# A change to a kernel

A Trainium2 kernel in raw Bass. Each change is traced through the code before it is run; then its result is given, and at the end why.

## The inputs

From the reference program:

~~~python
kernel_name = 'mk_seq_postln_d1_jaxref_r8_1f2560'
_drawn_inputs = setup_inputs
def setup_inputs(seed: int=0):
    np.random.seed(seed)
    _w = jnp.asarray
    def _L0_attn_setup():
        import jax, jax.numpy as jnp
        import numpy as np
        import math
        NUM_HEADS = 16
        key = jax.random.key(seed)
        ks = jax.random.split(key, 5)
        B, S, D = (2, 256, 256)
        scale = 1.0 / math.sqrt(D)
        return {'x': jax.random.normal(ks[0], (B, S, D), dtype=jnp.float32), 'Wq': jax.random.normal(ks[1], (D, D), dtype=jnp.float32) * scale, 'Wk': jax.random.normal(ks[2], (D, D), dtype=jnp.float32) * scale, 'Wv': jax.random.normal(ks[3], (D, D), dtype=jnp.float32) * scale, 'Wp': jax.random.normal(ks[4], (D, D), dtype=jnp.float32) * scale}
    _L0_attn_in = _L0_attn_setup()
    def _L0_ffn_setup():
        import jax, jax.numpy as jnp
        import numpy as np
        H, I, E, K = (256, 96, 8, 2)
        NUM_LOADED = 8
        key = jax.random.key(seed)
        ks = jax.random.split(key, 5)
        scale = 0.02
        return {'hidden_states': jax.random.normal(ks[0], (2, 128, H), dtype=jnp.float32), 'router_w': jax.random.normal(ks[1], (E, H), dtype=jnp.float32) * scale, 'gate_w': jax.random.normal(ks[2], (E, I, H), dtype=jnp.float32) * scale, 'up_w': jax.random.normal(ks[3], (E, I, H), dtype=jnp.float32) * scale, 'down_w': jax.random.normal(ks[4], (E, H, I), dtype=jnp.float32) * scale}
    _L0_ffn_in = _L0_ffn_setup()
    _d = {'L0_attn_x': _L0_attn_in['x'], 'L0_attn_Wq': _L0_attn_in['Wq'], 'L0_attn_Wk': _L0_attn_in['Wk'], 'L0_attn_Wv': _L0_attn_in['Wv'], 'L0_attn_Wp': _L0_attn_in['Wp'], 'L0_ffn_router_w': _L0_ffn_in['router_w'], 'L0_ffn_gate_w': _L0_ffn_in['gate_w'], 'L0_ffn_up_w': _L0_ffn_in['up_w'], 'L0_ffn_down_w': _L0_ffn_in['down_w']}
    _x0 = _d['L0_attn_x']
    _d['L0_attn_x'] = jax.random.normal(jax.random.fold_in(jax.random.key(seed), 1), (2, 512, 256), dtype=_x0.dtype)
    del _x0
    return _d
def setup_inputs(seed=0):
    import zlib
    import numpy as np
    out = dict(_drawn_inputs(seed))
    spreads = {}
    factors = {'L0_ffn_router_w': 8.0,
     'L0_ffn_gate_w': 7.777,
     'L0_ffn_up_w': 7.713,
     'L0_ffn_down_w': 7.692}
    for name, (base, spread) in spreads.items():
        noise = np.random.default_rng([zlib.crc32(name.encode()), seed]).standard_normal(out[name].shape)
        drawn = base * np.exp(spread * noise) if base else spread * noise
        out[name] = jnp.asarray(drawn.astype(out[name].dtype))
    for name, factor in factors.items():
        out[name] = (out[name] * factor).astype(out[name].dtype)
    return out
~~~

## The kernel

This version passes the check below. Parts that the changes do not touch are left out, as marked.

~~~python
from contextlib import ExitStack
import concourse.bass as bass
from concourse import mybir
F32 = mybir.dt.float32
F32R = mybir.dt.float32r
BF16 = mybir.dt.bfloat16
U32 = mybir.dt.uint32
ALU = mybir.AluOpType
ACT = mybir.ActivationFunctionType
AX = mybir.AxisListType
P = 128
B, S, D = 2, 512, 256
H, HD = 16, 16
KC = D // P
NT = S // P
QH = 4
NQ = H // QH
G = B * NQ
E, I = 8, 96
EI = E * I
FC = EI // P
# ... lines 22 to 86 stand in the diff
    for n, line in enumerate(["L L GU SG CB1 L GT HL1 L DN0",
                              "GU SG L L CB2 GT HL2 DN1",
                              "L L GU SG CB3 GT HL3 DN2",
# ... lines 90 to 96 left out
        for word in line.split():
# ... lines 98 to 100 left out
            plan += links[0:1] if not step else [(step, batch, 0)] if step in ("YS", "YR", "LN2") else [(step, *m)]
            if word == "L":
                links.pop(0)
# ... lines 104 to 113 stand in the diff
        def sb(name, shape, dt=F32):
            return ctx.enter_context(nc.sbuf_tensor(name, shape, dt))
        def sem(name):
            return ctx.enter_context(nc.semaphore(name))
# ... lines 118 to 120 left out
        gu_raw = early[:, 0:KC * 2 * EI].rearrange("p (k n) -> p k n", k=KC)
        wp = sb("wp", [P, KC, D])
        wd_raw = sb("wd_raw", [P, FC, D])
        wr_raw = sb("wr_raw", [P, KC, E])
        wr = sb("wr", [P, KC, 2 * E], F32R)
        x = sb("x", [P, B * NT, D])
        qk = [sb(f"qk{b}", [P, 4, KC, S], F32R) for b in range(B)]
# ... lines 128 to 140 stand in the diff
        silu_g = temps[:, 0:2 * S].rearrange("p (r n) -> p r n", r=2)
        gated = temps[:, 2 * S:5 * S].rearrange("p (r n) -> p r n", r=3)
        hidden = temps[:, 5 * S:7 * S].rearrange("p (r n) -> p r n", r=2)
# ... lines 144 to 150 stand in the diff
        mv = sb("mv", [P, 2 * B * NT, 2])
        var_eps = sb("var_eps", [P, 2 * B * NT])
        rstd = sb("rstd", [P, 2 * B * NT])
# ... lines 154 to 163 left out
        c1 = sb("c1", [P, NT, E])
        coef = sb("coef", [P, NT, E])
        coefhl = sb("coefhl", [P, NT, 2 * E])
# ... lines 167 to 189 stand in the diff
        proj = sem("proj")
        qk_hi = sem("qk_hi")
# ... lines 192 to 200 stand in the diff
        nm_lo = sem("nm_lo_done")
        nm_in = [sem("nm_in_hi"), sem("nm_in_lo")]
        s2 = sem("s2")
        exp_done = sem("exp_done")
        masked = sem("masked")
        pv = sem("pv")
        ot_copied = sem("ot_copied")
        m_full = sem("m_full")
# ... lines 209 to 231 left out
        hid_lo = sem("hid_lo")
        down = sem("down")
        stored = sem("stored")
# ... lines 235 to 241 stand in the diff
        @block.sync
        def _(sp):
            for k in range(KC):
# ... lines 245 to 288 stand in the diff
                        sp.dma_start(out_d[:, t:t + 2, :], x[:, t:t + 2, :]).then_inc(stored, 16)
            sp.wait_ge(stored, 16 * B * NT // 2)
        @block.gpsimd
        def _(pool):
            made = 0
            def make(ins):
                nonlocal made
                made += 1
# ... lines 297 to 312 stand in the diff
            make(nc.gpsimd.memset(minus_half[:, :], -0.5))
            for e in range(E):
                make(nc.gpsimd.memset(iota_e[:, e:e + 1], float(e)))
            make(nc.gpsimd.memset(spread[:, :], 0.0))
            for n in range(2):
                v = spread[:, :].rearrange("p (e i) -> p e i", e=E)
                make(nc.gpsimd.affine_select(out=v, in_=v, compare_op=ALU.not_equal, fill=1.0, base=-E * n,
                                             pattern=[[-1, E], [0, I]], channel_multiplier=1))
            make(nc.gpsimd.tensor_copy(spread_r[:, :], spread[:, :]))
            make(nc.gpsimd.tensor_copy(ident_r[:, :], ident[:, :]))
            pool.wait_ge(ld_wr, 16)
# ... lines 324 to 327 left out
            def then(ins):
                nonlocal own
                own += 1
# ... lines 331 to 346 stand in the diff
                                            ALU.subtract).then_inc(gu_split, 1)
                if step == "WL":
                    pool.wait_ge(wd_hi_done, u + 1)
                    nc.gpsimd.tensor_tensor(wd_hl[:, 1, u, :], wd_raw[:, u, :], wd_hl[:, 0, u, :].bitcast(F32),
                                            ALU.subtract).then_inc(wd_split, 1)
                if step == "RS" or step == "YS":
                    first = NT * g if step == "RS" else NT * (B + g)
# ... lines 354 to 361 left out
        def _(act):
            act.dma_start(wqkv[:, 1], wqkv_d[:, 1]).then_inc(ld_w[1], 16)
            act.dma_start(wqkv[:, 0], wqkv_d[:, 0]).then_inc(ld_w[0], 16)
            for step, g, u in PLAN:
# ... lines 366 to 372 stand in the diff
                    nc.scalar.copy(vv[:, t:t + 2, :, 0:HD],
                                   src[:, :].rearrange("p (t h d) -> p t h d", t=2, h=H)).then_inc(v_done, 1)
                    if (step, g, u) in LATE:
# ... lines 376 to 408 stand in the diff
                        act.wait_ge(m_full, MISC["OT", g - 2, 0] + 1)
                    nc.scalar.copy(ot[:, g % 2, :], pv_bank[:, :]).then_inc(ot_copied, 1)
                elif step == "OTR":
                    act.wait_ge(m_full, MISC[step, g, u] + 1)
                    if g == 0 and u == 0:
                        act.wait_ge(consts, CONSTS_ALL)
                    nc.scalar.copy(attnT[:, u, :], misc[:, :]).then_inc(m_read, 1)
                elif step == "XT":
                    act.wait_ge(m_full, MISC[step, g, u] + 1)
                    nc.scalar.copy(x1T[:, 0, g, u, :], misc[:, :]).then_inc(x1T_hi, 1)
                elif step == "RL":
                    act.wait_ge(m_full, MISC[step, g, u] + 1)
                    nc.scalar.copy(lgT[:, :], misc[0:2 * E, :]).then_inc(m_read, 1)
                elif step == "RW":
                    act.wait_ge(gap_done, g + 1)
                    nc.scalar.activation(th[:, :], gap[:, :], ACT.Tanh, scale=0.5).then_inc(th_done, 1)
                elif step == "SG":
                    n = FC * g + u
                    act.wait_ge(gate, n + 1)
                    if n == 0:
                        act.wait_ge(gu_split, PIECES)
# ... lines 430 to 432 left out
                elif step == "CB":
# ... lines 434 to 437 left out
                    nc.scalar.copy(h_hl[:, n % 3, 0, :], hidden[:, n % 2, :]).then_inc(hid_hi, 1)
        @block.vector
        def _(dve):
# ... lines 441 to 453 left out
            def norm_apply(n, src):
                dve.wait_ge(rstd_done, n // 2 + 1)
                for i in range(n, n + 2):
                    last = nc.vector.tensor_scalar(x[:, i % (B * NT), :], src[i - n], mv[:, i, 0:1], rstd[:, i:i + 1],
                                                   ALU.subtract, ALU.mult)
                last.then_inc(ln_done, 1)
            def y_tiles(g, m):
# ... lines 461 to 497 stand in the diff
                    dve.wait_ge(nm_lo, g + 1)
                    dve.sem_inc(m_read, 1)
                elif step == "OT":
                    m = misc[:, :].rearrange("p (t h c) -> p t h c", t=NT, h=QH)
                    dve.wait_ge(m_full, MISC[step, g, u] + 1)
                    if g == NQ:
                        dve.wait_ge(m_full, MISC["OTR", 0, 1] + 1)
# ... lines 505 to 509 left out
                    dve.wait_ge(attn_done, g + 1)
                    dve.sem_inc(m_read, 1)
                elif step == "Y":
# ... lines 513 to 518 stand in the diff
                    dve.wait_ge(m_read, MISC[step, g, u] + 1)
                    norm_stats(t, [x[:, t, :], x[:, t + 1, :]])
# ... lines 521 to 523 left out
                elif step == "YS":
                    for m in range(2):
                        dve.wait_ge(down, 2 * (FC * g + FC - 1) + m + 1)
# ... lines 527 to 534 left out
                elif step == "XT":
                    dve.wait_ge(x1T_hi, KC * g + u + 1)
                    nc.vector.tensor_tensor(x1T[:, 1, g, u, :], misc[:, :], x1T[:, 0, g, u, :].bitcast(F32),
                                            ALU.subtract).then_inc(x1T_done, 1)
                    dve.wait_ge(x1T_done, KC * g + u + 1)
                    dve.sem_inc(m_read, 1)
                elif step == "RT":
                    m = misc[:, 0:NT * 2 * E].rearrange("p (t n) -> p t n", t=NT)
                    dve.wait_ge(m_full, MISC[step, g, u] + 1)
                    then(nc.vector.tensor_copy(lg2[:, :, :], m[:, :, E:2 * E]))
                    nc.vector.tensor_tensor(lg[:, :, :], m[:, :, 0:E], lg2[:, :, :], ALU.add).then_inc(m_read, 1)
                    dve.wait_ge(m_read, MISC[step, g, u] + 1)
# ... lines 547 to 572 left out
                elif step == "RC":
                    dve.wait_ge(m_full, MISC[step, g, u] + 1)
                    nc.vector.tensor_copy(coefT[:, g, :], misc[0:2 * E, :]).then_inc(coefT_done, 1)
# ... lines 576 to 591 left out
                elif step == "HL":
                    n = FC * g + u
                    dve.wait_ge(hid_hi, n + 1)
                    nc.vector.tensor_tensor(h_hl[:, n % 3, 1, :], hidden[:, n % 2, :], h_hl[:, n % 3, 0, :].bitcast(F32),
                                            ALU.subtract).then_inc(hid_lo, 1)
        @block.tensor
        def _(pe):
            def misc_free(step):
                if step in chain(1) and step != ("OTR", 1, 0):
# ... lines 601 to 609 stand in the diff
                    if g == 0 and (step == "PROJ" and u < 2 or step == "V" and u == 0):
                        pe.wait_ge(ld_w[1 - u % 2 if step == "PROJ" else 2], 16)
                    if step == "PROJ" and g == 1 and u == 0:
# ... lines 613 to 624 stand in the diff
                    if step == "PROJ":
                        c = u // 2
                        for k in range(KC):
# ... lines 628 to 631 left out
                    else:
                        for m in range(2):
                            t = g * NT + 2 * u + m
                            for k in range(KC):
                                last = nc.tensor.matmul(dst[:, m * D:m * D + D], xT[:, k, t * P:t * P + P],
# ... lines 637 to 692 stand in the diff
                    pe.wait_ge(ot_copied, g + 1)
                    for t in range(NT):
                        last = nc.tensor.transpose(misc[:, t * P:t * P + P], ot[:, g % 2, t * P:t * P + P], ident[:, :])
                    last.then_inc(m_full, 1)
                elif step == "OTR":
                    misc_free((step, g, u))
                    pe.wait_ge(attn_done, NQ * (g + 1))
                    for t in range(NT):
                        last = nc.tensor.transpose(misc[:, t * P:t * P + P], attn[:, t, u * P:u * P + P], ident[:, :])
                    last.then_inc(m_full, 1)
                elif step == "Y":
                    misc_free((step, g, u))
                    pe.wait_ge(m_read, MISC["OTR", g, 1] + 1)
                    pe.wait_ge(ld_wp, 16)
# ... lines 707 to 711 left out
                    last.then_inc(m_full, 1)
                elif step == "XT":
# ... lines 714 to 717 left out
                    last.then_inc(m_full, 1)
                elif step == "RL":
                    misc_free((step, g, u))
                    pe.wait_ge(x1T_done, KC * (g + 1))
                    pe.wait_ge(consts, CONSTS_ALL)
# ... lines 723 to 726 left out
                    last.then_inc(m_full, 1)
                elif step == "RT":
                    misc_free((step, g, u))
                    pe.wait_ge(m_read, MISC["RL", g, 0] + 1)
# ... lines 731 to 733 left out
                    last.then_inc(m_full, 1)
                elif step == "RC":
# ... lines 736 to 739 left out
                    last.then_inc(m_full, 1)
                elif step == "GU":
                    n = FC * g + u
# ... lines 743 to 748 stand in the diff
                        if done is gate and n >= 2:
                            pe.wait_ge(gated_done, n - 1)
                        if done is up and n >= 1:
# ... lines 752 to 757 left out
                elif step == "CB":
                    n = FC * g + u
                    if n == 0:
                        pe.wait_ge(exp_done, NU * G)
# ... lines 762 to 767 left out
                elif step == "YR":
                    for t in range(NT):
                        for k in range(KC):
                            for part in (1, 0):
                                col = t % 2 * D + k * P
                                nc.tensor.matmul(y_bank[g][t // 2][:, col:col + P], x1T[:, part, g, k, t * P:t * P + P],
                                                 ident_r[:, :], start=False, stop=False, skip_group_check=True)
                elif step == "DN":
# ... lines 776 to 778 left out
                    if n == 0:
                        pe.wait_ge(wd_split, FC)
                        pe.wait_ge(exp_done, NU * G)
                    if n == FC:
                        pe.wait_ge(m_read, len(MISC))
# ... lines 784 to 791 left out
def kernel(L0_attn_x, L0_attn_Wq, L0_attn_Wk, L0_attn_Wv, L0_attn_Wp, L0_ffn_router_w, L0_ffn_gate_w, L0_ffn_up_w, L0_ffn_down_w):
    import numpy as np
    import concourse.bacc as bacc
    from concourse.bass_utils import run_bass_kernel_spmd
# ... lines 796 to 802 stand in the diff
    arrays = {
        "xT": rows(x.T), "x": rows(x),
        "wqkv": np.ascontiguousarray(np.stack([rows(by_group(wq)), rows(by_group(wk)), rows(wv.T)], axis=1)),
# ... lines 806 to 815 left out
~~~

## The check

Each version is built for the chip and then run in the instruction-level simulator with its race detector on. The run must end, and the outputs must be finite and agree with the reference within bounds. A version can fail by a data race, a semaphore race, a deadlock, NaN or inf, wrong values, a read of memory that it has not written, or a refusal by the build. The simulator fills memory that was never written with NaN and refuses most reads of bytes that still belong to an earlier tile.

## Change 1, to the kernel above

~~~diff
--- before.py
+++ after.py
@@ -22,65 +22,68 @@
 EPS = 1e-5
 SCALE = HD ** -0.5
 MASKED = -1e30
-PARTS = ((0, 1, 0), (2, 2, 3))
-MAXROW = 96
-SLOT = [0, 1, 2, 3, 0, 1, 2, 0]
-SLOTS = 4
-FILLS = [SLOT[:g + 1].count(SLOT[g]) for g in range(G)]
-SEG = [0, 512, 896, 1152]
+HALF = P // 2
+HI_ROWS = 3 * HD
+ROWS = HI_ROWS + 2
+CHUNKS = B * KC
+FILL_OF = [0, 1, 2, 2, 3, 4, 5, 5]
 PTW = 1280
 VW = 32
-UNITS1 = [(3, [h]) for h in range(4)] + [(2, [h]) for h in range(4)] + [(1, [0, 1]), (1, [2, 3]), (0, [0, 1, 2, 3])]
-UNITS2 = [(3 - t, hs) for t, hs in UNITS1]
+UNITS1 = [(0, ((3, 0),)), (1, ((3, 0),)), (0, ((2, 0), (0, 384))), (1, ((2, 0), (0, 384))), (None, ((1, 0),))]
+UNITS2 = [(0, ((0, 0),)), (1, ((0, 0),)), (0, ((1, 0), (3, 384))), (1, ((1, 0), (3, 384))), (None, ((2, 0),))]
 NU = len(UNITS1)
-MASK_MADE = 2
-IDENT_MADE = 4
-SLOT_MADE = [0, 5, 6, 7]
-CONSTS = 9
+PT_AT = [0, 0, 512, 512, 1024]
+SEG = [0, 512, 1024, 896]
+PV_ORDER = [0, 1, 3, 2]
+MASKS = {1: [0], 3: [512, 896], 4: [1024]}
+MASK_MADE = 3
+IDENT_MADE = 5
+ONES_MADE = 6
+CONSTS = ONES_MADE + CHUNKS - 1 + 2
 CONSTS_ALL = CONSTS + E + 8
 WARM = 7
-MASK_AFTER = [4, 8, 10, 11]
 PIECES = KC * 2 * EI // D
-PV_UNITS = [2, 4, 6, 8]
-LEAD = NU + 8
+GU_LOADS = 4
+LEAD = 9
 def chain(b):
     return [("OTR", b, 0), ("OTR", b, 1), ("Y", b, 0), ("Y", b, 1), ("RS", b, 0), ("LN1", b, 0), ("XT", b, 0), ("XT", b, 1),
             ("RL", b, 0), ("RT", b, 0), ("RW", b, 0), ("RC", b, 0)]
 def make_plan():
-    plan = [(step, 0, n) for n in range(4) for step in ("PROJ", "PL")] + [("V", 0, 0)]
-    projections = {2: ("V", 0, 1), 5: ("PROJ", 1, 0), 6: ("PL", 1, 0), 9: ("PROJ", 1, 1), 11: ("PL", 1, 1),
-                   14: ("PROJ", 1, 2), 16: ("PL", 1, 2), LEAD + 2: ("PROJ", 1, 3), LEAD + 3: ("PL", 1, 3),
-                   LEAD + 9: ("V", 1, 0), LEAD + 20: ("V", 1, 1)}
-    links = dict(zip([(5, 2), (5, 4), (5, 6), (5, 7), (5, 8), (6, 0), (6, 3), (6, 6), (6, 9), (7, 0), (7, 1), (7, 4)], chain(0)))
-    split_from, first_expert = (5, 5), (7, 2)
+    plan = [(step, 0, n) for n in range(4) for step in ("PROJ", "PL")] + [("V", 0, 0), ("V", 0, 1)]
+    projections = {4: ("PROJ", 1, 0), 5: ("PL", 1, 0), 6: ("PROJ", 1, 1), 7: ("PL", 1, 1), 11: ("PROJ", 1, 2), 12: ("PL", 1, 2),
+                   13: ("PROJ", 1, 3), 14: ("PL", 1, 3), 16: ("V", 1, 0), 18: ("V", 1, 1)}
+    links = {(5, 0): 1, (5, 1): 2, (5, 2): 3, (5, 3): 5, (6, 0): 7, (6, 1): 8, (6, 2): 9, (6, 3): 10, (6, 4): 11, (7, 0): 12}
+    to_do = chain(0)
     for s in range(G * NU + LEAD):
         if s < G * NU:
             plan.append(("S1", s // NU, s % NU))
         if s in projections:
             plan.append(projections[s])
-        if NU < s < (G + 1) * NU and s % NU in (2, 3):
-            plan.append(("NM" if s % NU == 2 else "NL", s // NU - 1, 0))
         if s >= LEAD:
             g, u = divmod(s - LEAD, NU)
             plan.append(("S2", g, u))
-            if g >= 1 and u in PV_UNITS:
-                plan.append(("PV", g - 1, PV_UNITS.index(u)))
-            if g >= 1 and u == 8:
+            if u == 4:
+                plan.append(("PV", g, 0))
+            if g >= 1 and u in (0, 1, 2):
+                plan.append(("PV", g - 1, u + 1))
+            if g >= 1 and u == 2:
                 plan.append(("OC", g - 1, 0))
-            if g >= 2 and u == 0:
-                plan.append(("OT", g - 2, 0))
-            if (g, u) in links:
-                plan.append(links[g, u])
-            if (g, u) == first_expert:
+            if g >= 1 and u == 4:
+                plan.append(("OT", g - 1, 0))
+            while (g, u) in links and len(chain(0)) - len(to_do) < links[g, u]:
+                plan.append(to_do.pop(0))
+            if g == 7 and u == 2:
                 plan.append(("GU", 0, 0))
-            if g in (3, 4, 5) and u in (1, 3, 5, 7):
-                plan.append(("GH", 0, 4 * (g - 3) + u // 2))
-            if 0 <= s - LEAD - NU * split_from[0] - split_from[1] < PIECES:
-                plan.append(("GL", 0, s - LEAD - NU * split_from[0] - split_from[1]))
-            if g == 6 and u < FC:
-                plan.append(("WH", 0, u))
-    plan += [("SG", 0, 0), ("GT", 0, 0), ("PV", G - 1, 0), ("PV", G - 1, 1), ("OT", G - 2, 0)]
-    plan += [("PV", G - 1, 2), ("PV", G - 1, 3), ("OC", G - 1, 0)] + [("WL", 0, c) for c in range(FC)]
+            if NU * 4 + 3 <= s - LEAD < NU * 4 + 3 + PIECES:
+                plan += [("GH", 0, s - LEAD - NU * 4 - 3), ("GL", 0, s - LEAD - NU * 4 - 3)]
+            if (g, u) in ((4, 0), (4, 1), (4, 2), (5, 0), (5, 1), (5, 2)):
+                n = 3 * (g - 4) + u
+                plan += [("WH", 0, n), ("WL", 0, n)]
+        if s >= NU and s % NU == 0 and s <= G * NU:
+            plan += [("NM", s // NU - 1, 0), ("NL", s // NU - 1, 0)]
+    assert not to_do
+    plan += [("SG", 0, 0), ("GT", 0, 0)]
+    plan += [("PV", G - 1, 1), ("PV", G - 1, 2), ("PV", G - 1, 3), ("OC", G - 1, 0)]
     plan += [("GU", 0, 1), ("SG", 0, 1), ("GT", 0, 1), ("CB", 0, 0), ("OT", G - 1, 0), ("HL", 0, 0)]
     plan += [("GU", 0, 2), ("SG", 0, 2), ("GT", 0, 2)]
     links = chain(1)
@@ -104,10 +107,14 @@
     assert not links
     return plan
 PLAN = make_plan()
-EARLY = {s: n for n, s in enumerate([s for s in PLAN[:PLAN.index(("S2", 0, 0))] if s[0] in ("PROJ", "V")])}
+EARLY = {s: n for n, s in enumerate([s for s in PLAN[:PLAN.index(("S2", 0, 0))] if s[0] in ("PROJ", "V") and s[1] == 0])}
 LATE = [s for s in PLAN if s[0] in ("PROJ", "V") and s not in EARLY]
-EARLY_QK = sum(s[0] == "PROJ" for s in EARLY)
-EARLY_V = len(EARLY) - EARLY_QK
+SCORES = [s for s in PLAN if s[0] in ("S1", "S2")]
+LAST_S1 = SCORES.index(("S1", G - 1, NU - 1))
+UNIT_OF = {}
+for n, s in enumerate(SCORES):
+    UNIT_OF[s] = n % 3 if n <= LAST_S1 else 1 + (n - LAST_S1) % 2
+BEFORE = {s: ([r for r in SCORES[:n] if UNIT_OF[r] == UNIT_OF[s]] or [None])[-1] for n, s in enumerate(SCORES)}
 MISC = {s: n for n, s in enumerate([s for s in PLAN if s in LATE or s[0] in ("NM", "OT", "OTR", "Y", "XT", "RL", "RT", "RC")])}
 def layer_kernel(nc, xT_d, x_d, wqkv_d, wp_d, wr_d, wgu_d, wd_d, out_d):
     with ExitStack() as ctx:
@@ -128,13 +135,11 @@
         gu_hi = qk[0][:, 0:3].rearrange("p a k n -> p (a k n)").rearrange("p (k n) -> p k n", k=KC)
         gu_lo = qk[1][:, 0:3].rearrange("p a k n -> p (a k n)").rearrange("p (k n) -> p k n", k=KC)
         vv = sb("vv", [P, B * NT, H, VW])
-        own_slots = sb("own_slots", [P, SLOTS - 1, 2, QH, S], F32R)
-        x1T = sb("x1T", [P, 2, B, KC, S], F32R)
-        stack = [own_slots[:, n] for n in range(SLOTS - 1)]
-        stack.append(x1T[:, :].rearrange("p a b k n -> p (a b k n)").rearrange("p (a h n) -> p a h n", a=2, h=QH))
-        flat = [v.rearrange("p a h n -> p (a h n)") for v in stack[:-1]]
+        stack = [sb(f"stack{n}", [P, QH, 2, S], F32R) for n in range(CHUNKS)]
+        flat = [v[:, :].rearrange("p h a n -> p (h a n)") for v in stack]
+        x1T = flat[0].rearrange("p (a b k n) -> p a b k n", a=2, b=B, k=KC)
+        wd_hl = flat[1][:, 0:2 * FC * D].rearrange("p (a c n) -> p a c n", a=2, c=FC)
         h_hl = flat[2][:, 0:3 * 2 * S].rearrange("p (r a n) -> p r a n", r=3, a=2)
-        wd_hl = flat[1][:, 0:2 * FC * D].rearrange("p (a c n) -> p a c n", a=2, c=FC)
         pt = sb("pt", [P, 2, QH, PTW])
         warm = pt[:, 1, 0, 0:S // 2].bitcast(BF16)
         temps = early
@@ -144,7 +149,7 @@
         ot = sb("ot", [P, 2, S])
         attn = sb("attn", [P, NT, D])
         attnT = sb("attnT", [P, KC, S])
-        mx = sb("mx", [P, 2, QH, NT])
+        mx = sb("mx", [P, 2, 2, 2, NT])
         nm = [sb("nm_hi", [QH * NT, P], F32R), sb("nm_lo", [QH * NT, P], F32R)]
         rden = sb("rden", [P, 2, NT, QH])
         stats = sb("stats", [P, 2 * B * NT, 6])
@@ -167,23 +172,26 @@
         coefT = qk[0][0:2 * E, 3, :, :]
         ident = sb("ident", [P, P])
         ident_r = sb("ident_r", [P, P], F32R)
-        mask = sb("mask", [P, S], BF16)
+        mask = sb("mask", [P, 2, P], BF16)
+        ident_b = sb("ident_b", [P, P], BF16)
         spread = attnT[0:2 * E].rearrange("p k n -> p (k n)")[:, 0:EI]
         spread_r = sb("spread_r", [2 * E, EI], F32R)
         iota_e = sb("iota_e", [P, E])
         minus_half = sb("minus_half", [P, NT])
-        bank = [ctx.enter_context(nc.psum_tensor(f"bank{n}", [P, 512], F32)) for n in range(8)]
-        s1_bank, s2_bank, pv_bank = bank[0:3], [bank[3], bank[4], bank[6]], bank[5]
-        proj_bank = bank[3:6]
-        ffn_bank, coef_bank, y_bank = bank[0:3], bank[6], [bank[3:5], [bank[5], bank[7]]]
+        unit = [ctx.enter_context(nc.psum_tensor(f"unit{n}", [P, 2, 512], F32)) for n in range(3)]
+        bank = [unit[n // 2][:, n % 2] for n in range(6)]
+        bank += [ctx.enter_context(nc.psum_tensor(f"bank{n}", [P, 512], F32))[:, :] for n in (6, 7)]
+        pv_bank, proj_bank = bank[6], bank[2:8]
+        ffn_bank, coef_bank, y_bank = bank[0:3], bank[5], [bank[3:5], bank[6:8]]
         def misc_bank(step):
-            return bank[5] if step in chain(1) and (MISC[step] - MISC["OTR", 1, 0]) % 2 else bank[7]
+            return bank[6] if step in chain(1) and (MISC[step] - MISC["OTR", 1, 0]) % 2 else bank[7]
         def gate_bank(n):
             return ffn_bank[2 * n % 3]
         def up_bank(n):
             return ffn_bank[(2 * n + 1) % 3]
         ld_xT = [sem(n) for n in ("ld_xT0_k0", "ld_xT0_k1", "ld_xT1")]
-        ld_wp, ld_x, ld_wr, ld_gu, ld_wd = (sem(n) for n in ("ld_wp", "ld_x", "ld_wr", "ld_gu", "ld_wd"))
+        ld_wp, ld_x, ld_wr, ld_wd = (sem(n) for n in ("ld_wp", "ld_x", "ld_wr", "ld_wd"))
+        ld_gu = [sem(f"ld_gu{n}") for n in range(GU_LOADS)]
         ld_w = [sem(f"ld_w{n}") for n in "qkv"]
         consts = sem("consts")
         pool_own = sem("pool_own")
@@ -192,9 +200,8 @@
         qk_lo = sem("qk_lo")
         v_done = sem("v_done")
         warm_set = sem("warm_set")
-        slot0_set = sem("slot0_set")
-        ones_in = sem("ones_in")
-        filled = [sem(f"filled{n}") for n in range(SLOTS)]
+        ones_set = sem("ones_set")
+        filled = [sem(f"filled{n}") for n in range(FILL_OF[-1] + 1)]
         s1 = sem("s1")
         s1_read = sem("s1_read")
         nm_hi = sem("nm_hi_done")
@@ -235,7 +242,7 @@
         def projected(eng, step):
             if step in EARLY:
                 eng.wait_ge(proj, EARLY[step] + 1)
-                return proj_bank[EARLY[step] % 3]
+                return proj_bank[EARLY[step]]
             eng.wait_ge(m_full, MISC[step] + 1)
             return misc_bank(step)
         block = ctx.enter_context(nc.Block())
@@ -245,44 +252,61 @@
                 sp.dma_start(xT[:, k, 0:S], xT_d[:, k, 0:S]).then_inc(ld_xT[k], 16)
             sp.dma_start(wqkv[:, 2], wqkv_d[:, 2]).then_inc(ld_w[2], 16)
             sp.dma_start(xT[:, :, S:2 * S], xT_d[:, :, S:2 * S]).then_inc(ld_xT[KC], 16)
-            def fill(g):
-                b, c, r = g // NQ, g % NQ // 2, 64 * (g % 2)
-                if FILLS[g] > 1:
-                    sp.wait_ge(s2, NU * (max(n for n in range(g) if SLOT[n] == SLOT[g]) + 1))
-                elif g == 0:
-                    sp.wait_ge(slot0_set, 3)
+            def fill(f):
+                g = FILL_OF.index(f)
+                b, c = g // NQ, g % NQ // 2
+                if f == 0:
+                    sp.wait_ge(ones_set, 1)
                 else:
-                    sp.wait_ge(consts, SLOT_MADE[g])
-                for part in range(4):
-                    sp.wait_ge(qk_lo if part % 2 else qk_hi, 4 * b + 2 * c + part // 2 + 1)
-                    for n in range(3):
-                        if PARTS[part // 2][n] == part:
-                            sp.dma_start(stack[SLOT[g]][HD * n:HD * n + HD, part // 2, :, :].bitcast(F32),
-                                         qk[b][r:r + 64, part, c, :].bitcast(F32)).then_inc(filled[SLOT[g]], 16)
+                    sp.wait_ge(consts, ONES_MADE + g // 2)
+                for n in range(3):
+                    if n == 0:
+                        sp.wait_ge(qk_hi, 4 * b + 2 * c + 2)
+                    else:
+                        sp.wait_ge(qk_lo, 4 * b + 2 * c + n)
+                    parts = (slice(1, 3), slice(0, 3, 2), slice(1, 4, 2))[n]
+                    for a in range(2):
+                        if c == 0:
+                            r, heads = HALF * a + HALF // 2 * (g % 2), slice(2 * (g % 2), 2 * (g % 2) + 2)
+                            src = qk[b][r:r + HALF // 2, parts, c, :]
+                        else:
+                            heads = slice(0, QH)
+                            src = qk[b][HALF * a:HALF * a + HALF, parts, c, :]
+                        row = HALF * a + HD * n
+                        sp.dma_start(stack[2 * b + c][row:row + HD, heads, :, :].bitcast(F32),
+                                     src.bitcast(F32)).then_inc(filled[f], 16)
             sp.dma_start(wr_raw[:, :, :], wr_d).then_inc(ld_wr, 16)
             fill(0)
             fill(1)
-            for n in range(1, SLOTS):
-                sp.dma_start(stack[n][MAXROW:MAXROW + 2, 0].bitcast(F32),
-                             stack[0][MAXROW:MAXROW + 2, 0].bitcast(F32)).then_inc(ones_in, 16)
             fill(2)
             for step, g, u in PLAN:
                 if step in ("NM", "NL"):
                     n = 0 if step == "NM" else 1
                     sp.wait_ge((nm_hi, nm_lo)[n], g + 1)
-                    sp.dma_start(stack[SLOT[g]][MAXROW + n:MAXROW + n + 1, 1, :, :].bitcast(F32),
-                                 nm[n][:, :].bitcast(F32)).then_inc(nm_in[n], 16)
-                    if step == "NL" and g == 0:
+                    row = HI_ROWS + n
+                    for p in range(2):
+                        sp.dma_start(stack[g // 2][row:row + HALF + 1:HALF, 2 * (g % 2) + p, 1, :].bitcast(F32),
+                                     nm[n][2 * NT * p:2 * NT * p + 2 * NT, :].bitcast(F32)).then_inc(nm_in[n], 16)
+                if step == "NL":
+                    if g == 0:
+                        sp.dma_start(x[:, 0:NT, :], x_d[:, 0:NT, :]).then_inc(ld_x, 16)
+                        sp.dma_start(wp[:, :, :], wp_d).then_inc(ld_wp, 16)
+                    if g == 1:
                         fill(3)
-                        sp.dma_start(x[:, :, :], x_d).then_inc(ld_x, 16)
-                        sp.dma_start(wp[:, :, :], wp_d).then_inc(ld_wp, 16)
+                    if g == 2:
+                        fill(4)
+                    if g == 3:
+                        fill(5)
+                        sp.wait_ge(m_full, MISC[LATE[-1]] + 1)
+                        sp.dma_start(gu_raw[:, 0, 0:EI], wgu_d[:, 0, 0:EI]).then_inc(ld_gu[0], 16)
+                        sp.dma_start(gu_raw[:, 0, EI:2 * EI], wgu_d[:, 0, EI:2 * EI]).then_inc(ld_gu[1], 16)
+                    if g == 4:
+                        sp.dma_start(gu_raw[:, 1, 0:EI], wgu_d[:, 1, 0:EI]).then_inc(ld_gu[2], 16)
+                        sp.dma_start(gu_raw[:, 1, EI:2 * EI], wgu_d[:, 1, EI:2 * EI]).then_inc(ld_gu[3], 16)
+                    if g == 2:
                         sp.dma_start(wd_raw[:, :, :], wd_d).then_inc(ld_wd, 16)
-                    if step == "NL" and g == 2:
-                        sp.wait_ge(m_full, MISC[LATE[-1]] + 1)
-                        sp.dma_start(gu_raw, wgu_d).then_inc(ld_gu, 16)
-                if step == "S2" and u == NU - 1:
-                    for n in [n for n in range(g + 1, G) if SLOT[n] == SLOT[g]][0:1]:
-                        fill(n)
+                    if g == 5:
+                        sp.dma_start(x[:, NT:2 * NT, :], x_d[:, NT:2 * NT, :]).then_inc(ld_x, 16)
                 if step == "LN2":
                     for t in range(g * NT, g * NT + NT, 2):
                         sp.wait_ge(ln_done, (B * NT + t) // 2 + 1)
@@ -297,16 +321,18 @@
                 ins.then_inc(consts, 1)
                 pool.wait_ge(consts, made)
             make(nc.gpsimd.memset(mask[:, :], 0.0))
-            make(nc.gpsimd.affine_select(out=mask[:, S - P:S], in_=mask[:, S - P:S], compare_op=ALU.is_ge, fill=MASKED, base=0,
-                                         pattern=[[-1, P]], channel_multiplier=1))
+            make(nc.gpsimd.affine_select(out=mask[:, :], in_=mask[:, :], compare_op=ALU.is_ge, fill=MASKED, base=0,
+                                         pattern=[[0, 2], [-1, P]], channel_multiplier=1))
+            make(nc.gpsimd.memset(ident[:, :], 0.0))
             assert made == MASK_MADE
-            make(nc.gpsimd.memset(ident[:, :], 0.0))
             make(nc.gpsimd.affine_select(out=ident[:, :], in_=ident[:, :], compare_op=ALU.not_equal, fill=1.0, base=0,
                                          pattern=[[-1, P]], channel_multiplier=1))
+            make(nc.gpsimd.tensor_copy(ident_b[:, :], ident[:, :]))
             assert made == IDENT_MADE
-            for n in range(1, SLOTS):
-                make(nc.gpsimd.memset(stack[n][0:MAXROW].bitcast(F32), 0.0))
-                assert made == SLOT_MADE[n]
+            make(nc.gpsimd.memset(stack[0][:, 2:4, 0].bitcast(F32), 1.0))
+            assert made == ONES_MADE
+            for n in range(1, CHUNKS):
+                make(nc.gpsimd.memset(stack[n][:, :, 0].bitcast(F32), 1.0))
             make(nc.gpsimd.memset(vv[:, :, :, HD:HD + 1], 1.0))
             make(nc.gpsimd.memset(vv[:, :, :, HD + 1:VW], 0.0))
             assert made == CONSTS
@@ -331,16 +357,16 @@
                 ins.then_inc(pool_own, 1)
                 pool.wait_ge(pool_own, own)
             for step, g, u in PLAN:
-                if step == "S2" and u + 1 in MASK_AFTER:
-                    j = MASK_AFTER.index(u + 1)
+                if step == "S2" and u in MASKS:
                     pool.wait_ge(exp_done, NU * g + u + 1)
-                    v = pt[:, g % 2, :, SEG[j]:SEG[j] + P]
-                    nc.gpsimd.affine_select(out=v, in_=v, compare_op=ALU.is_ge, fill=0.0, base=0,
-                                            pattern=[[0, QH], [1, P]], channel_multiplier=-1).then_inc(masked, 1)
+                    for at in MASKS[u]:
+                        v = pt[:, g % 2, :, at:at + P]
+                        nc.gpsimd.affine_select(out=v, in_=v, compare_op=ALU.is_ge, fill=0.0, base=0,
+                                                pattern=[[0, QH], [1, P]], channel_multiplier=-1).then_inc(masked, 1)
                 if step == "GL":
                     if u == 0:
-                        for n in range(SLOTS):
-                            pool.wait_ge(filled[n], 96 * SLOT.count(n))
+                        for n in range(3, 6):
+                            pool.wait_ge(filled[n], 96)
                     k, cols = u // 6, slice(u % 6 * D, u % 6 * D + D)
                     pool.wait_ge(gu_hi_done, u + 1)
                     nc.gpsimd.tensor_tensor(gu_lo[:, k, cols], gu_raw[:, k, cols], gu_hi[:, k, cols].bitcast(F32),
@@ -366,7 +392,7 @@
                 misc = misc_bank((step, g, u)) if (step, g, u) in MISC else None
                 if step == "PROJ":
                     src = projected(act, (step, g, u))
-                    nc.scalar.copy(qk[g][:, 2 * (u % 2), u // 2, :], src[:, :]).then_inc(qk_hi, 1)
+                    nc.scalar.copy(qk[g][:, 1 + u % 2, u // 2, :], src[:, :]).then_inc(qk_hi, 1)
                 elif step == "V":
                     src = projected(act, (step, g, u))
                     t = g * NT + 2 * u
@@ -376,33 +402,37 @@
                         act.wait_ge(v_done, 2 * g + u + 1)
                         act.sem_inc(m_read, 1)
                 elif step == "GH":
+                    if u % 3 == 0:
+                        act.wait_ge(ld_gu[u // 3], 16)
                     if u == 0:
-                        act.wait_ge(ld_gu, 16)
-                        for n in range(SLOTS):
-                            act.wait_ge(filled[n], 96 * SLOT[:NQ].count(n))
+                        for n in range(3):
+                            act.wait_ge(filled[n], 96)
                     k, cols = u // 6, slice(u % 6 * D, u % 6 * D + D)
                     nc.scalar.copy(gu_hi[:, k, cols], gu_raw[:, k, cols]).then_inc(gu_hi_done, 1)
                 elif step == "WH":
                     if u == 0:
                         act.wait_ge(ld_wd, 16)
-                        act.wait_ge(s2, NU * 6)
+                        act.wait_ge(s2, NU * 4)
                     nc.scalar.copy(wd_hl[:, 0, u, :], wd_raw[:, u, :]).then_inc(wd_hi_done, 1)
                 elif step == "NM":
                     act.wait_ge(m_full, MISC[step, g, u] + 1)
                     if g >= 1:
-                        act.wait_ge(nm_in[0], 16 * g)
+                        act.wait_ge(nm_in[0], 32 * g)
                         act.wait_ge(nm_lo, g)
                     nc.scalar.mul(nm[0][:, :], misc[0:QH * NT, 0:P], -1.0).then_inc(nm_hi, 1)
                 elif step == "S2":
-                    j, heads = UNITS2[u]
-                    w = S - P * j
-                    n = NU * g + u
-                    act.wait_ge(s2, n + 1)
+                    act.wait_ge(s2, NU * g + u + 1)
                     if g >= 2 and u == 0:
                         act.wait_ge(pv, NT * (g - 1))
-                    nc.scalar.activation(pt[:, g % 2, heads[0]:heads[-1] + 1, SEG[j]:SEG[j] + w],
-                                         s2_bank[n % 3][:, 0:w * len(heads)].rearrange("p (h n) -> p h n", h=len(heads)),
-                                         ACT.Exp, scale=SCALE).then_inc(exp_done, 1)
+                    p = pt[:, g % 2].rearrange("p (a q) n -> p a q n", a=2)
+                    scores = unit[UNIT_OF[step, g, u]]
+                    if u < NU - 1:
+                        nc.scalar.activation(p[:, :, u % 2, PT_AT[u]:PT_AT[u] + 512], scores[:, :, :],
+                                             ACT.Exp, scale=SCALE).then_inc(exp_done, 1)
+                    else:
+                        nc.scalar.activation(p[:, :, :, PT_AT[u]:PT_AT[u] + 256],
+                                             scores[:, :, :].rearrange("p a (q n) -> p a q n", q=2),
+                                             ACT.Exp, scale=SCALE).then_inc(exp_done, 1)
                 elif step == "OC":
                     act.wait_ge(pv, NT * (g + 1))
                     if g >= 2:
@@ -461,37 +491,35 @@
                 t = g * NT + 2 * m
                 return [x[:, t, :], x[:, t + 1, :]] if g < B - 1 else [y_bank[g][m][:, 0:D], y_bank[g][m][:, D:2 * D]]
             nc.vector.memset(warm[:, :], 0.0).then_inc(warm_set, 1)
-            for side in range(2):
-                nc.vector.memset(stack[0][0:MAXROW, side].bitcast(F32), 0.0).then_inc(slot0_set, 1)
-            nc.vector.memset(stack[0][MAXROW:MAXROW + 2, 0].bitcast(F32), 1.0).then_inc(slot0_set, 1)
+            nc.vector.memset(stack[0][:, 0:2, 0].bitcast(F32), 1.0).then_inc(ones_set, 1)
             for step, g, u in PLAN:
                 misc = misc_bank((step, g, u)) if (step, g, u) in MISC else None
                 if step == "PL":
-                    side = 2 * (u % 2)
+                    side = u % 2
                     src = projected(dve, ("PROJ", g, u))
                     dve.wait_ge(qk_hi, 4 * g + u + 1)
-                    nc.vector.tensor_tensor(qk[g][:, side + 1, u // 2, :], src[:, :],
-                                            qk[g][:, side, u // 2, :].bitcast(F32), ALU.subtract).then_inc(qk_lo, 1)
+                    nc.vector.tensor_tensor(qk[g][:, 3 * side, u // 2, :], src[:, :],
+                                            qk[g][:, 1 + side, u // 2, :].bitcast(F32), ALU.subtract).then_inc(qk_lo, 1)
                     if ("PROJ", g, u) in LATE:
                         dve.wait_ge(qk_lo, 4 * g + u + 1)
                         dve.sem_inc(m_read, 1)
                 elif step == "S1":
-                    t, heads = UNITS1[u]
-                    w = P * (t + 1)
-                    n = NU * g + u
-                    dve.wait_ge(s1, n + 1)
-                    if n == 0:
-                        dve.wait_ge(consts, MASK_MADE)
-                    for m, h in enumerate(heads):
-                        scores = s1_bank[n % 3][:, m * w:m * w + w]
-                        last = nc.vector.tensor_tensor_reduce(scores, scores, mask[:, S - w:S], 1.0, MASKED, ALU.add,
-                                                              ALU.max, mx[:, g % 2, h, t:t + 1])
+                    p, blocks = UNITS1[u]
+                    scores = unit[UNIT_OF[step, g, u]]
+                    dve.wait_ge(s1, NU * g + u + 1)
+                    for t, col in blocks:
+                        w = P * (t + 1)
+                        if p is None:
+                            src = scores[:, :, :].rearrange("p a (q n) -> p a q n", q=2)
+                            last = nc.vector.tensor_reduce(mx[:, g % 2, :, :, t].rearrange("p q a -> p a q"), src, axis=AX.X, op=ALU.max)
+                        else:
+                            last = nc.vector.tensor_reduce(mx[:, g % 2, p, :, t], scores[:, :, col:col + w], axis=AX.X, op=ALU.max)
                     last.then_inc(s1_read, 1)
                 elif step == "NL":
                     misc = misc_bank(("NM", g, u))
                     dve.wait_ge(nm_hi, g + 1)
                     if g >= 1:
-                        dve.wait_ge(nm_in[1], 16 * g)
+                        dve.wait_ge(nm_in[1], 32 * g)
                     nc.vector.scalar_tensor_tensor(out=nm[1][:, :], in0=misc[0:QH * NT, 0:P], scalar=-1.0,
                                                    in1=nm[0][:, :].bitcast(F32), op0=ALU.mult,
                                                    op1=ALU.subtract).then_inc(nm_lo, 1)
@@ -513,6 +541,8 @@
                     dve.wait_ge(m_full, MISC[step, g, u] + 1)
                     if g == 0 and u == 0:
                         dve.wait_ge(ld_x, 16)
+                    if g == 1 and u == 0:
+                        dve.wait_ge(ld_x, 32)
                     t = g * NT + 2 * u
                     own_x = x[:, t:t + 2, :].rearrange("p t n -> p (t n)")
                     nc.vector.tensor_tensor(own_x, misc[:, :], own_x, ALU.add).then_inc(m_read, 1)
@@ -601,9 +631,19 @@
                     pe.wait_ge(m_read, MISC[step] - 1)
                 elif MISC[step] >= 1:
                     pe.wait_ge(m_read, MISC[step])
+                else:
+                    pe.wait_ge(v_done, 2)
+            def unit_free(step):
+                before = BEFORE[step]
+                if before is None and UNIT_OF[step] == 2:
+                    pe.wait_ge(qk_lo, 4)
+                elif before is not None and before[0] == "S1":
+                    pe.wait_ge(s1_read, NU * before[1] + before[2] + 1)
+                elif before is not None:
+                    pe.wait_ge(exp_done, NU * before[1] + before[2] + 1)
             pe.wait_ge(warm_set, 1)
             for _ in range(WARM):
-                nc.tensor.matmul(s1_bank[0][:, :], warm[:, 0:P], warm[:, :], start=True, stop=True)
+                nc.tensor.matmul(bank[0][:, :], warm[:, 0:P], warm[:, :], start=True, stop=True)
             for step, g, u in PLAN:
                 misc = misc_bank((step, g, u)) if (step, g, u) in MISC else None
                 if step in ("PROJ", "V"):
@@ -613,12 +653,7 @@
                         pe.wait_ge(ld_xT[KC], 16)
                     if (step, g, u) in EARLY:
                         n = EARLY[step, g, u]
-                        dst = proj_bank[n % 3]
-                        before = [s for s, m in EARLY.items() if m == n - 3]
-                        if before and before[0][0] == "PROJ":
-                            pe.wait_ge(qk_lo, 4 * before[0][1] + before[0][2] + 1)
-                        elif before:
-                            pe.wait_ge(v_done, 2 * before[0][1] + before[0][2] + 1)
+                        dst = proj_bank[n]
                     else:
                         dst = misc
                         misc_free((step, g, u))
@@ -637,56 +672,69 @@
                                                         wqkv[:, 2, k, :], start=(k == 0), stop=(k == KC - 1))
                     last.then_inc(proj if (step, g, u) in EARLY else m_full, 1)
                 elif step == "S1":
-                    t, heads = UNITS1[u]
-                    w = P * (t + 1)
-                    n = NU * g + u
+                    p, blocks = UNITS1[u]
+                    scores = unit[UNIT_OF[step, g, u]]
                     if u == 0:
-                        pe.wait_ge(filled[SLOT[g]], 96 * FILLS[g])
-                    if n >= 3:
-                        pe.wait_ge(s1_read, n - 2)
-                    for m, h in enumerate(heads):
-                        last = nc.tensor.matmul(s1_bank[n % 3][:, m * w:m * w + w],
-                                                stack[SLOT[g]][0:MAXROW, 1, h, t * P:t * P + P],
-                                                stack[SLOT[g]][0:MAXROW, 0, h, 0:w], start=True, stop=True)
+                        pe.wait_ge(filled[FILL_OF[g]], 96)
+                    if g == 0 and u == 0:
+                        pe.wait_ge(consts, IDENT_MADE)
+                    unit_free((step, g, u))
+                    for t, col in blocks:
+                        w = P * (t + 1)
+                        for q in range(2) if p is None else (p,):
+                            for a in range(2):
+                                rows, h = slice(HALF * a, HALF * a + HI_ROWS), 2 * (g % 2) + q
+                                to = col if p is not None else q * w
+                                nc.tensor.matmul(scores[:, a, to:to + w], stack[g // 2][rows, h, 1, t * P:t * P + P],
+                                                 stack[g // 2][rows, h, 0, 0:w], start=(to == 0), stop=False,
+                                                 skip_group_check=True)
+                    for a in range(2):
+                        if p is None:
+                            diag = scores[:, a, :].rearrange("p (q n) -> p q n", q=2)[:, :, P:2 * P]
+                            last = nc.tensor.matmul(diag, ident_b[:, :], mask[:, :, :], start=False, stop=True,
+                                                    skip_group_check=True)
+                        else:
+                            n = len(blocks)
+                            last = nc.tensor.matmul(scores[:, a, S - n * P:S], ident_b[:, :],
+                                                    mask[:, 0:n, :].rearrange("p q n -> p (q n)"), start=False, stop=True,
+                                                    skip_group_check=True)
                     last.then_inc(s1, 1)
                 elif step == "NM":
                     pe.wait_ge(s1_read, NU * (g + 1))
                     misc_free((step, g, u))
                     if g == 0:
                         pe.wait_ge(consts, IDENT_MADE)
-                    nc.tensor.transpose(misc[0:QH * NT, 0:P], mx[:, g % 2].rearrange("p h t -> p (h t)"),
+                    nc.tensor.transpose(misc[0:QH * NT, 0:P], mx[:, g % 2].rearrange("p q a t -> p (q a t)"),
                                         ident[:, :]).then_inc(m_full, 1)
                 elif step == "S2":
-                    j, heads = UNITS2[u]
-                    w = S - P * j
-                    n = NU * g + u
-                    if n == 0:
-                        pe.wait_ge(qk_lo, EARLY_QK)
-                        pe.wait_ge(v_done, EARLY_V)
-                    if g == 1 and u == 0:
-                        pe.wait_ge(ones_in, 16 * (SLOTS - 1))
+                    p, blocks = UNITS2[u]
+                    scores = unit[UNIT_OF[step, g, u]]
                     if u == 0:
-                        pe.wait_ge(nm_in[0], 16 * (g + 1))
-                        pe.wait_ge(nm_in[1], 16 * (g + 1))
-                    if n >= 3:
-                        pe.wait_ge(exp_done, n - 2)
-                    for m, h in enumerate(heads):
-                        last = nc.tensor.matmul(s2_bank[n % 3][:, m * w:m * w + w],
-                                                stack[SLOT[g]][0:MAXROW + 2, 0, h, j * P:j * P + P],
-                                                stack[SLOT[g]][0:MAXROW + 2, 1, h, j * P:S], start=True, stop=True)
+                        pe.wait_ge(nm_in[0], 32 * (g + 1))
+                        pe.wait_ge(nm_in[1], 32 * (g + 1))
+                    unit_free((step, g, u))
+                    for j, col in blocks:
+                        w = S - P * j
+                        for q in range(2) if p is None else (p,):
+                            for a in range(2):
+                                rows, h = slice(HALF * a, HALF * a + ROWS), 2 * (g % 2) + q
+                                to = col if p is not None else q * w
+                                last = nc.tensor.matmul(scores[:, a, to:to + w], stack[g // 2][rows, h, 0, j * P:j * P + P],
+                                                        stack[g // 2][rows, h, 1, j * P:S], start=True, stop=True)
                     last.then_inc(s2, 1)
                 elif step == "PV":
-                    j = u
-                    pe.wait_ge(masked, NT * g + j + 1)
-                    if g == 0 and j == 0:
+                    j = PV_ORDER[u]
+                    pe.wait_ge(masked, NT * g + u + 1)
+                    if g == 0 and u == 0:
                         pe.wait_ge(consts, CONSTS)
-                    if g >= 1 and j == 0:
+                        pe.wait_ge(v_done, 2)
+                    if g >= 1 and u == 0:
                         pe.wait_ge(ot_copied, g)
                     for h in range(QH):
                         last = nc.tensor.matmul(pv_bank[32 * h:32 * h + VW, j * P:S],
                                                 vv[:, g // NQ * NT + j, g % NQ * QH + h, :],
-                                                pt[:, g % 2, h, SEG[j]:SEG[j] + S - P * j],
-                                                start=(j == 0), stop=(j == NT - 1))
+                                                pt[:, g % 2, 2 * (h % 2) + h // 2, SEG[j]:SEG[j] + S - P * j],
+                                                start=(u == 0), stop=(u == NT - 1), skip_group_check=True)
                     last.then_inc(pv, 1)
                 elif step == "OT":
                     misc_free((step, g, u))
@@ -743,6 +791,9 @@
                     if n == 0:
                         pe.wait_ge(gu_split, PIECES)
                         pe.wait_ge(s1_read, NU * G)
+                        pe.wait_ge(exp_done, max(NU * r[1] + r[2] + 1 for r in SCORES if r[0] == "S2" and UNIT_OF[r] == 0))
+                    if n == 1:
+                        pe.wait_ge(exp_done, NU * G)
                     if u == 0:
                         pe.wait_ge(x1T_done, KC * (g + 1))
                     for dst, col, done in ((gate_bank(n), u * P, gate), (up_bank(n), EI + u * P, up)):
@@ -796,7 +847,9 @@
     def rows(a):
         return np.ascontiguousarray(a.reshape(-1, P, a.shape[1]).transpose(1, 0, 2))
     def by_group(w):
-        return w.T.reshape(D, NQ, QH, HD).transpose(0, 1, 3, 2).reshape(D, D)
+        w = w.T.reshape(D, KC, 2, 2, 2, HD)
+        first, second = w[:, 0].transpose(0, 3, 1, 4, 2), w[:, 1].transpose(0, 3, 4, 1, 2)
+        return np.concatenate([first.reshape(D, P), second.reshape(D, P)], axis=1)
     x = np.asarray(L0_attn_x).reshape(B * S, D)
     wq, wk, wv, wp = (np.asarray(w) for w in (L0_attn_Wq, L0_attn_Wk, L0_attn_Wv, L0_attn_Wp))
     gate, up, down = (np.asarray(w) for w in (L0_ffn_gate_w, L0_ffn_up_w, L0_ffn_down_w))
~~~

### Trace

1. Hunks in order.
- Constants and plan: three two-bank score units, 5 units per group, LEAD 9, six fills.
- UNIT_OF and BEFORE give the unit rotation.
- SBUF: four `stack` tensors; x1T, wd_hl and h_hl alias stacks 0, 1 and 2; `mx` is [P,2,2,2,NT]; `mask` is smaller; `ident_b` is new.
- PSUM: units 0 to 2 are banks 0-5, then banks 6 and 7.
- Semaphores: `ld_gu` becomes four, `filled` six, `ones_set` is new.
- sync: new fills, two nm DMAs per part, `x` loaded in two halves on the single `ld_x`.
- Pool: constants, mask positions, filled waits.
- ACT: hi slots, exp shapes. DVE: tensor_reduce, `ld_x` waits of 16 and 32.
- PE: row pairs, mask matmul, unit_free, PV order, GU waits. Host: `by_group`.

2. Space. Old own_slots 48 KiB plus x1T 16 KiB equals four stacks of 4·2·512·4 = 16 KiB. `mask` shrinks from 1024 B to 512 B and `ident_b` adds 256 B. x1T needs 4096 elements, exactly stack 0; wd_hl 3072 and h_hl 3072 fit. PSUM is 3·2+2 = 8 banks.

3. Constants. Pool's `made`: mask 1 and 2, ident memset 3 (MASK_MADE), select 4, ident_b 5 (IDENT_MADE), ones 6, stacks 1-3 reach 9, vv 11 = CONSTS. Fills 2, 3, 4 and 5 have g = 2, 4, 5, 6 and wait 7, 8, 8, 9, matching stacks 1, 2, 2, 3.

4. Does the fill carry the right bytes? K hi is part 1, K lo 0, Q hi 2, Q lo 3. Slices give (1,2), (0,2), (1,3), so K is hi, lo, hi and Q is hi, hi, lo. `qk_hi` 4b+2c+2 and `qk_lo` +1, +2 cover each. Source [32,2,512] and destination [16,2,2,512] both flatten as d, q, side, n. `by_group` puts head 4i+2j+k at column 64k+32i+2d+j in the first half and 64k+4d+2i+j in the second, so a = k, q = j. PV reads `2 * (h % 2) + h // 2`, which is 2a+q. Increments are 3·2·16 = 96 per fill.

5. Ones and maxima. Side 0 is memset to 1 on all partitions; the fills cover 0-47 and 64-111, leaving 48, 49, 112, 113 at 1. Transposed `mx` row is 8q+4a+t; rows 8p to 8p+7 go to [2,512] on partitions row and row+64. `nm_in` climbs 32 per group, and ACT and DVE wait 32g before reusing nm, so S2's 32(g+1) takes only its own increments.

6. S1 accumulation. Unit 2 writes t=2 at 0:384 with start, then t=0 at 384:512 without; the first start cleared the bank's bits, so the second overwrites. The mask lands on 256:512, both diagonals. The last unit starts at to=0 only, with diagonals at 128:256 of each half. The two row tiles write different banks, which respects the collision rule in the Trainium skill's "PSUM — Partial Sum Buffer". Reads of 48 or 50 rows start at partition 0 or 64.

7. Early banks. Six EARLY steps take banks 2 to 7. Unit 1 (banks 2, 3) is first written after `filled[0]`, whose DMAs waited `qk_lo` 2. Unit 2 waits `qk_lo` 4. PV and the first misc step wait `v_done` 2. Could the removed n-3 waits matter? No early bank is used twice.

8. Rotation. S1(0,3) returns to unit 0 after `s1_read` 1; a later unit waits on DVE or ACT according to BEFORE. After S1(7,4), S2 alternates units 2 and 1. GU 0 takes banks 0 and 1 behind the last unit-0 exp; GU 1 takes bank 2 behind exp_done 40. CB's bank 5 and DN's banks 3, 4 also wait 40. Banks 6 and 7 for batch 1 wait `len(MISC)`.

9. Exp and PV. PT segments: j=0 at 0, j=1 at 512, j=3 at 896, j=2 at 1024. Masks finish in the order 0, 512, 896, 1024, the order of PV_ORDER, so `masked` 4g+u+1 names the right block. pt reuse waits pv 4(g-1). PV(g,0) needs OC(g-1), queued at (g,2) before (g,4).

10. Aliases. WH waits s2 20, the end of groups 2 and 3, before writing stack 1. XT at (6,0) follows ACT's exps of group 5, beyond stack 0's groups 0 and 1. GH waits fills 0-2, GL fills 3-5. `gu_raw` loads wait the last LATE projection. Each ld_gu semaphore takes one DMA, for pieces 0-2, 3-5, 6-8, 9-11.

11. Deadlock? NM(0) sits at s=5 and S2(0,0) at s=9. Fill 3 is issued after NL 1 (s=10) and needed at s=20; fill 5 after NL 3 (s=20), needed at s=30, with PROJ(1,3) at s=13. Waits point to earlier plan entries, so no cycle appears.

12. `ld_x`. The first half is issued at NL 0 (s=5), `.then_inc(ld_x, 16)`. The second is issued at `if g == 5`, s=30, on the same semaphore. DVE waits `dve.wait_ge(ld_x, 16)` at Y(0,0), placed at link (5,2): s = 9+27 = 36. Is the second DMA held until that wait has passed? sync waits only `nm_lo` 6, which DVE gives at NL 5, before Y(0,0). So the second DMA's increments can precede or overlap the wait.

13. Does anything make the first half complete before the second is issued? No printed line waits on `ld_x` earlier, and sync never does. The Trainium skill's "DMA: Bandwidth & Descriptors" says completion is not FIFO per issuing engine, and that two DMAs in flight on one semaphore can meet a threshold with mixed increments. Thus 16 may consist partly of second-half completions while the first half is formally unfinished. Y(1,0)'s 32 is complete and sound. DVE's lines 441-453 are left out; the printed ones hold no other wait.

14. Weighing. Data paths, layouts, banks and aliases close. The remaining fault is the threshold of 16 on `ld_x` with both loads able to be outstanding. In actual timing the first load has long landed, so values would likely be right; a detector that treats same-queue completions as ordered would let it through. The forecast is a semaphore race at Y(0,0), with a pass as the alternative.

Verdict before the run: it fails with a semaphore race (chance of passing: 38 in 100).

### Result

The version passed the check. It also gave the right result on a Trainium2 chip.

## Why change 1 passed

A near version failed with a data race:

~~~text
RaceCondition: Single-core race (core 0)
WRITE(stack1) without proper synchronization with prior op WRITE(stack1) which is Pool instruction #12, but this WRITE is only synchronized with Pool instructions through #11. The current op is SDMA packets on HWDGE queue of SP (qSPDynamicHW) engines 0,1,2,3,4,5,6,7,8,9,10,11,12,13,14,15 (#17 on engine 0).
Prior Instruction I-201 :  PL Memset wait:S[consts]>=6 out=[dt.float32@stack1_set:[[4096, 128], [1024, 4], [1, 512]]] mode=Const constant=1065353216  update:S[consts]++1
[cut]
~~~

From that version to this one:

~~~diff
--- before.py
+++ after.py
@@ -259,5 +259,5 @@
                     sp.wait_ge(ones_set, 1)
                 else:
-                    sp.wait_ge(consts, ONES_MADE + max(g // 2 - 1, 0))
+                    sp.wait_ge(consts, ONES_MADE + g // 2)
                 for n in range(3):
                     if n == 0:
~~~

The place most easily broken is the order between Pool's ones and the fills, because both write side 0 of the same stack. `make(nc.gpsimd.memset(stack[n][:, :, 0].bitcast(F32), 1.0))` covers all 128 partitions, and a fill then overwrites rows 0-47 and 64-111.

`made` is 6 after stack 0's memset and 7, 8, 9 after stacks 1, 2, 3. `sp.wait_ge(consts, ONES_MADE + g // 2)` makes fills 1 to 5 (g = 1, 2, 4, 5, 6) wait for 6, 7, 8, 8, 9, the memset of the stack each one writes.

The near version used `max(g // 2 - 1, 0)`, so fill 2 waited only for 6. Its message names that pair: the stack1 memset, Pool instruction #12, which itself waits for `consts` 6, and a DMA write synchronized only through #11. Fills 3, 4 and 5 were one short as well (not run to a message).

The shared `ld_x` also holds. The second load follows `nm_lo` 6, hence S1 of group 5, hence `filled[4]` at 96. Fill 4's DMAs were issued after the first load on the same row. By the DMA page's rule for k, both use 16 engines, and each engine's semaphore write lands only after its earlier writes. The first load is therefore complete before the second is issued.

The trace in hindsight. The forecast was wrong. Step 13 failed: "No printed line waits on `ld_x` earlier, and sync never does" is true but does not show that both loads can be in flight. Step 12 stopped at `nm_lo` 6 without following it back through `nm_hi`, NM, `s1_read` and S1 to `pe.wait_ge(filled[FILL_OF[g]], 96)`.

Fills 3 and 4 are issued after the first `x` load. Fill 3's source has 32 partitions and its destination 16, so k is 16, as for the 128-partition load. The non-FIFO warning that step 13 cited concerns a later DMA on fewer engines. The same passage says that the increment is a strongly ordered write, which closes this case.

Step 14's guess that a detector merely lets the race through is also unfounded: the `ld_x` fault it supposes is absent from the passing version. Step 3 had the numbers of the real risk right, and step 5 stated that the memset covers all partitions and the fills cover part of them, but neither step joined the two into a write order that must hold.

To carry over. When two DMAs share a semaphore and a wait takes only the first's 16, trace the second's issue back through every wait, including later DMAs on the same queue and all the same engines whose full count was awaited. When a memset lies under a DMA fill, recount the wait for each buffer.
